# A change to a kernel

A Trainium2 kernel in raw Bass. Each change is traced through the code before it is run; then its result is given, and at the end why.

## The inputs

From the reference program:

~~~python
kernel_name = 'mk_flamingo_gated_d1_seqx_r8_d6c229'
~~~

The reference program's inputs, by name, type and shape:

~~~text
x: float32 [4, 256, 256]
ctx_2048: float32 [4, 256, 256]
g_xattn: float32 [1]
g_ffn: float32 [1]
L0_ffn_gate_w: float32 [8, 256]
L0_ffn_shared_gate_w: float32 [1, 256]
L0_ffn_wg: float32 [8, 176, 256]
L0_ffn_wu: float32 [8, 176, 256]
L0_ffn_wd: float32 [8, 256, 176]
L0_ffn_swg: float32 [704, 256]
L0_ffn_swu: float32 [704, 256]
L0_ffn_swd: float32 [256, 704]
~~~

## The kernel

This version passes the check below. Parts that the changes do not touch are left out, as marked.

~~~python
# ... lines 1 to 4 stand in the diff
B, S, D = 4, 256, 256
T = B * S
TILES = T // P
HALVES = 2
HT = TILES // HALVES
HN = HT * P
HB = B // HALVES
BT = S // P
KC = D // P
E, TOP = 8, 4
EI, SI = 176, 704
ROWS = E * EI + SI
FULL = ROWS // P
LAST = ROWS - FULL * P
UNITS = FULL + 1
MOE = E * EI // P
assert E * EI % P == 0
SHORT = UNITS - MOE - 1
# ... lines 23 to 29 stand in the diff
WC = GU + D
GUL = KC * P
LN_EPS = 1e-5
FP8_MAX, ACT_EPS, W_EPS = 448.0, 1e-4, 1e-6
EXP_BITS = 0x7F800000
SUBNORMAL = 2.0 ** -6
MAGIC = 1.5 * 2.0 ** 20
# ... lines 37 to 41 left out
def flamingo_gated_block(nc, xs, ctx_t, g_x, g_f, gate_t, w_full, w_last, out_t):
    rows_dram = nc.dram_tensor("rows_dram", (HALVES, G, HN), F32).ap()
    with ExitStack() as stack:
        def sb(name, shape, dt=F32):
            return stack.enter_context(nc.sbuf_tensor(name, shape, dt))
# ... lines 47 to 58 left out
        x1t = sb("x1t", [P, KC, T])
        h_hi = sb("h_hi", [P, KC, T], F32R)
        h_lo = sb("h_lo", [P, KC, T], F32R)
# ... lines 62 to 78 left out
        safe_c = sb("safe_c", [P, HALVES, CB])
        scl_c = sb("scl_c", [P, HALVES, CB])
        deq = sb("deq", [P, TILES, KC, 2])
# ... lines 82 to 93 stand in the diff
        earlier = sb("earlier", [P, E, E])
        rank = sb("rank", [P, HT, E])
        wsum = sb("wsum", [P, HT, 2])
        comb = sb("comb", [P, HT, G])
        comb_rows = sb("comb_rows", [G, HN])
        mix_b = sb("mix_b", [P, MOE, HN])
        sg_b = sb("sg_b", [P, HN])
        w_raw = sb("w_raw", [P, RING, WC])
        w_hi = sb("w_hi", [P, 2, WC], F32R)
        w_lo = sb("w_lo", [P, 2, WC], F32R)
        silu = sb("silu", [P, 2, HN])
        a_hi = sb("a_hi", [P, 2, HN], F32R)
        a_lo = sb("a_lo", [P, 2, HN], F32R)
# ... lines 107 to 112 stand in the diff
        OUT = bank[3:5]
        P0, P1, P2 = bank[5:8]
        BLK = (P0, P0)
        QT = (GATE, OUT[0], P1, P1)
        ATT = ((UP[0], UP[1]), (P1, P2), (P0, P2), (P0, P2))
        X1T = (OUT[1], P0, P1, P0)
        Y2T = (OUT[0], P1, P1, P2)
        LOGIT = (P0, P1)
        LOGIT_T = (P2, P0)
        COMBT = (P1, P2)
# ... lines 123 to 126 left out
        w_landed = [sem(f"w_landed{i}") for i in range(RING)]
# ... lines 128 to 132 left out
        tanh_done, gate_hi_done, gate_split = sem("tanh_done"), sem("gate_hi_done"), sem("gate_split")
# ... lines 134 to 139 left out
        logits_ready, logits_copied, logits_t = sem("logits_ready"), sem("logits_copied"), sem("logits_t")
        lg_ready, ex_in_ready, ex_ready = sem("lg_ready"), sem("ex_in_ready"), sem("ex_ready")
# ... lines 142 to 144 left out
        xq_ready, xqt_psum, xqt_ready = sem("xq_ready"), sem("xqt_psum"), sem("xqt_ready")
        att_ready, res0_ready = sem("att_ready"), sem("res0_ready")
        x1_ready, y2_ready = sem("x1_ready"), sem("y2_ready")
        var1_ready, rstd1_ready = sem("var1_ready"), sem("rstd1_ready")
        x1t_psum, x1t_copied = sem("x1t_psum"), sem("x1t_copied")
        y2t_psum, h_hi_done, h_lo_done = sem("y2t_psum"), sem("h_hi_done"), sem("h_lo_done")
# ... lines 151 to 154 left out
        a_hi_done, a_lo_done = sem("a_hi_done"), sem("a_lo_done")
        out_done, out_read, fin_done = sem("out_done"), sem("out_read"), sem("fin_done")
# ... lines 157 to 170 left out
        def _(sp):
            def load_x(b):
                sp.dma_start(x[:, tile_slice(b), :], xs[:, tile_slice(b), :]).then_inc(x_landed[b], 16)
            def load_w(n):
                c, slot = ORDER[n % UNITS], n % RING
                if n >= RING:
                    sp.wait_ge(d_lo_done, n - RING + 1)
                    sp.wait_ge(gu_lo_done, n - RING + 1)
                if c < FULL:
                    sp.dma_start(w_raw[:, slot, :], w_full[c]).then_inc(w_landed[slot], 16)
                else:
                    sp.dma_start(w_raw[:, slot, 0:GUL + D], w_last).then_inc(w_landed[slot], 16)
            def spread_rows(h):
# ... lines 184 to 186 left out
                if h == 1:
                    sp.wait_ge(out_read, 2)
                sp.dma_start(sg_b[:], rows_dram[h, E:G, :].to_broadcast((P, HN))).then_inc(sg_landed, 16)
# ... lines 190 to 198 left out
            sp.dma_start(gate_raw[:, :, 0:GP], gate_t).then_inc(gate_w_landed, 16)
            sp.dma_start(g_raw[:, 0:1], g_x.to_broadcast((P, 1))).then_inc(gates_landed, 16)
            sp.dma_start(g_raw[:, 1:2], g_f.to_broadcast((P, 1))).then_inc(gates_landed, 16)
            load_w(0)
            load_w(1)
            load_x(2)
# ... lines 205 to 220 stand in the diff
                sp.dma_start(out_t[k, :, HN:T], fin[:, k, :]).then_inc(stored, 16)
            sp.wait_ge(stored, 16 * HALVES * KC)
        @block.gpsimd
        def _(pool):
            nc.gpsimd.memzero(gate_raw[:]).then_inc(gate_zeroed, 1)
            nc.gpsimd.memset(eye[:], 0.0).then_inc(ident_filled, 1)
# ... lines 227 to 229 left out
            nc.gpsimd.affine_select(out=eye[:], in_=eye[:], compare_op=ALU.not_equal, fill=1.0, base=0,
                                    pattern=[[-1, P]], channel_multiplier=1).then_inc(ident_filled, 1)
            nc.gpsimd.memset(earlier[:], 0.0).then_inc(ident_filled, 1)
# ... lines 233 to 238 stand in the diff
                nc.gpsimd.tensor_tensor(root[:, b], ve[:, b], halves[:], ALU.pow).then_inc(root_ready, 1)
            def inverse_std1(b):
                pool.wait_ge(var1_ready, b + 1)
                nc.gpsimd.tensor_tensor(rstd1[:, tile_slice(b)], ve1[:, tile_slice(b)], halves[:, 0, :], ALU.pow)\
                    .then_inc(rstd1_ready, 1)
            def add_magic(b):
                pool.wait_ge(ctx_magic, b - HB + 1)
                val = cw[:, b].rearrange("p k n c -> p (k n c)")
                nc.gpsimd.tensor_tensor(val, val, ce[:, b].rearrange("p k n c -> p (k n c)"), ALU.add).then_inc(pool_did, 1)
            def subtract_magic(b):
                pool.wait_ge(pool_did, b - HB + 1)
                nc.gpsimd.tensor_tensor(cq[:, b].rearrange("p k c -> p (k c)"), cw[:, b].rearrange("p k n c -> p (k n c)"),
                                        ce[:, b].rearrange("p k n c -> p (k n c)"), ALU.subtract).then_inc(cq_ready[b], 1)
            def low_gu(n):
                cols = GUL if n % UNITS == SHORT else GU
                pool.wait_ge(gu_hi_done, n + 1)
                nc.gpsimd.tensor_tensor(w_lo[:, n % 2, 0:cols], w_raw[:, n % RING, 0:cols],
                                        w_hi[:, n % 2, 0:cols].bitcast(F32), ALU.subtract).then_inc(gu_lo_done, 1)
            def low_d(n):
                rows, at = (LAST, GUL) if n % UNITS == SHORT else (P, GU)
# ... lines 259 to 293 stand in the diff
        def _(a):
# ... lines 295 to 301 stand in the diff
                    last = nc.scalar.activation(xc[:, j].rearrange("p k c -> p (k c)"), x[:, j, :], ACT.Identity,
                                                bias=neg_mean[:, j:j + 1])
                last.then_inc(centred, 1)
            def scale_ctx(b):
                h, per = b // HB, 2 * KC
                a.wait_ge(ctx_scales, h + 1)
                for i in range(per):
                    at = (b % HB) * per + i
                    last = nc.scalar.activation(cw[:, b, i // 2, i % 2, :], cw[:, b, i // 2, i % 2, :], ACT.Copy,
                                                scale=scl_c[:, h, at:at + 1])
                last.then_inc(ctx_scaled, 1)
            def scale_x(b):
                a.wait_ge(mul_x_ready, b + 1)
                for j in tiles(b):
                    for k in range(KC):
                        last = nc.scalar.activation(xc[:, j, k, :], xc[:, j, k, :], ACT.Copy, scale=mul_x[:, j, k:k + 1])
                last.then_inc(x_scaled, 1)
            def copy_xqt(b):
                a.wait_ge(xqt_psum, b + 1)
                nc.scalar.activation(xqt[:, b], qt_view(b), ACT.Copy).then_inc(xqt_ready, 1)
            def residual0(b):
                a.wait_ge(att_ready, b + 1)
                a.wait_ge(deq_ready, b // HB + 1)
                for jj, j in enumerate(tiles(b)):
                    for n in range(2):
                        last = nc.scalar.activation(y2[:, j, n * P:(n + 1) * P], ATT[b][0][:, jj * D + n * P:jj * D + (n + 1) * P],
                                                    ACT.Copy, scale=deq[:, j, 0, n:n + 1])
                last.then_inc(res0_ready, 1)
            def copy_x1t(b):
                a.wait_ge(x1t_psum, b + 1)
                nc.scalar.activation(x1t[:, :, b * S:(b + 1) * S], X1T[b][:].rearrange("p (k t) -> p k t", k=KC), ACT.Copy)\
                    .then_inc(x1t_copied, 1)
            def high_h(b):
                a.wait_ge(y2t_psum, b + 1)
                nc.scalar.activation(h_hi[:, :, b * S:(b + 1) * S], Y2T[b][:].rearrange("p (k t) -> p k t", k=KC), ACT.Copy)\
# ... lines 337 to 349 stand in the diff
                    a.wait_ge(rows_stored, 16)
                nc.scalar.activation(comb_rows[:], COMBT[h][0:G, :], ACT.Copy).then_inc(rows_ready, 1)
            def high_gu(n):
                cols = GUL if n % UNITS == SHORT else GU
                a.wait_ge(w_landed[n % RING], 16 * (n // RING + 1))
                if n >= 2:
                    if (n - 2) % UNITS == SHORT:
                        a.wait_ge(gate_done, n - 1)
                    else:
# ... lines 359 to 366 stand in the diff
                a.wait_ge(gate_done, n + 1)
                if i < SHORT:
                    nc.scalar.activation(silu[:, n % 2, :], GATE[:], ACT.Silu).then_inc(silu_done, 1)
                elif i == SHORT:
                    nc.scalar.activation(silu[0:LAST, n % 2, :], GATE[0:LAST, :], ACT.Silu).then_inc(silu_done, 1)
                else:
                    nc.scalar.activation(GATE[:], GATE[:], ACT.Silu).then_inc(silu_done, 1)
            def high_a(n):
                rows = LAST if n % UNITS == SHORT else P
                a.wait_ge(act_done, n + 1)
                nc.scalar.activation(a_hi[0:rows, n % 2, :], UP[n % 2][0:rows, :], ACT.Copy).then_inc(a_hi_done, 1)
            def front(n):
                if n + 1 < 2 * UNITS:
                    high_gu(n + 1)
            def middle(n):
                silu_unit(n)
                high_d(n)
            def unit(n):
                front(n)
                middle(n)
                high_a(n)
# ... lines 388 to 391 left out
            nc.scalar.activation(g_tanh[:], g_raw[:], ACT.Tanh).then_inc(tanh_done, 1)
            scale_ctx(0)
            scale_x(1)
            scale_ctx(1)
# ... lines 396 to 485 stand in the diff
            steps = [0]
            def did(ins):
                steps[0] += 1
                ins.then_inc(dve_did, 1)
                return steps[0]
            def after(step):
                v.wait_ge(dve_did, step)
# ... lines 493 to 498 left out
            def moments(which, src, b):
                for j in tiles(b):
                    last = nc.vector.bn_stats(bn[:, which, j, :], src[:, j, :])
                after(did(last))
                for j in tiles(b):
                    last = nc.vector.bn_aggr(mv[:, which, j, :], bn[:, which, j, :])
# ... lines 505 to 517 left out
            def scales_ctx(h):
# ... lines 519 to 521 left out
                nc.vector.tensor_scalar(scl_c[:, h, :], scl_c[:, h, :], FP8_MAX, None, ALU.mult).then_inc(ctx_scales, 1)
# ... lines 523 to 543 left out
            def max_x(b):
                v.wait_ge(centred, b + 1)
                return did(nc.vector.tensor_reduce(amax_x[:, tile_slice(b), :], xc[:, tile_slice(b)],
                                                   op=ALU.max, axis=AX.X, apply_absolute_value=True))
# ... lines 548 to 555 left out
            def exponents_x(b):
                v.wait_ge(x_scaled, b + 1)
                flat = "p j k c -> p (j k c)"
                return did(exponents(xe[:, tile_slice(b)].rearrange(flat), xc[:, tile_slice(b)].rearrange(flat)))
            def magic_x(b, exponents_step):
                after(exponents_step)
                mag = xe[:, tile_slice(b)].rearrange("p j k c -> p (j k c)")
                return did(nc.vector.tensor_scalar(mag, mag, SUBNORMAL, MAGIC, ALU.max, ALU.mult))
            def round_x(b, magic_step):
                flat = "p j k c -> p (j k c)"
                val, mag = xc[:, tile_slice(b)].rearrange(flat), xe[:, tile_slice(b)].rearrange(flat)
                after(magic_step)
                after(did(nc.vector.tensor_tensor(val, val, mag, ALU.add)))
                nc.vector.tensor_tensor(xq[:, tile_slice(b)].rearrange(flat), val, mag, ALU.subtract).then_inc(xq_ready, 1)
            def dequant_scales(h):
# ... lines 571 to 583 left out
                last.then_inc(deq_ready, 1)
            def residual1(b):
                v.wait_ge(att_ready, b + 1)
                v.wait_ge(deq_ready, b // HB + 1)
                for jj, j in enumerate(tiles(b)):
                    for n in range(2):
                        ns = slice(n * P, (n + 1) * P)
                        last = nc.vector.scalar_tensor_tensor(x1[:, j, ns], ATT[b][1][:, jj * D + n * P:jj * D + (n + 1) * P],
# ... lines 592 to 598 left out
            def stats_x1(b):
                v.wait_ge(x1_ready, b + 1)
                moments(1, x1, b)
                nc.vector.tensor_scalar(ve1[:, tile_slice(b)], mv[:, 1, tile_slice(b), 1], LN_EPS, None, ALU.add)\
                    .then_inc(var1_ready, 1)
            def norm_x1(b):
                v.wait_ge(rstd1_ready, b + 1)
                for j in tiles(b):
                    last = nc.vector.tensor_scalar(y2[:, j, :], x1[:, j, :], mv[:, 1, j, 0:1], rstd1[:, j:j + 1],
                                                   ALU.subtract, ALU.mult)
                last.then_inc(y2_ready, 1)
            def low_h(b):
                ts = slice(b * S, (b + 1) * S)
# ... lines 612 to 621 stand in the diff
                v.wait_ge(lg_ready, h + 1)
                l = lg[:, :, 0:E]
                li = l.unsqueeze(3).to_broadcast((P, HT, E, E))
                lj = l.unsqueeze(2).to_broadcast((P, HT, E, E))
                maxed = did(nc.vector.tensor_reduce(lmax[:], l, op=ALU.max, axis=AX.X))
                equal = did(nc.vector.tensor_tensor(eq[:], lj, li, ALU.is_equal))
                after(maxed)
                nc.vector.tensor_tensor(ex_in[:, :, 0:E], l, lmax[:].unsqueeze(2).to_broadcast((P, HT, E)), ALU.subtract)
                nc.vector.tensor_scalar(ex_in[:, :, E:G], lg[:, :, E:G], -1.0, None, ALU.mult).then_inc(ex_in_ready, 1)
                nc.vector.tensor_tensor(gt[:], lj, li, ALU.is_gt)
                return equal
            def route_rank(equal):
                after(equal)
                after(did(nc.vector.tensor_tensor(eq[:], eq[:], earlier[:].unsqueeze(1).to_broadcast((P, HT, E, E)), ALU.mult)))
                after(did(nc.vector.tensor_tensor(gt[:], gt[:], eq[:], ALU.add)))
                return did(nc.vector.tensor_reduce(rank[:], gt[:], op=ALU.add, axis=AX.X))
            def route_weigh(h, ranked):
                after(ranked)
                v.wait_ge(ex_ready, h + 1)
# ... lines 641 to 648 left out
                nc.vector.tensor_copy(comb[:, :, E:G], wsum[:, :, 1:2]).then_inc(comb_done, 1)
            def mixed(n):
                c = ORDER[n % UNITS]
                v.wait_ge(silu_done, n + 1)
                v.wait_ge(mix_landed[c], 16 * len(SEGMENTS[c]) * (n // UNITS + 1))
                nc.vector.tensor_tensor(silu[:, n % 2, :], GATE[:], mix_b[:, c, :], ALU.mult).then_inc(mixed_done, 1)
            def gated(n):
                i = n % UNITS
                if i > SHORT:
                    v.wait_ge(mixed_done, mixes(n))
                else:
                    v.wait_ge(silu_done, n + 1)
                if i == SHORT:
                    if n >= 2:
                        v.wait_ge(a_lo_done, n - 1)
                    nc.vector.tensor_tensor(UP[n % 2][0:LAST, :], silu[0:LAST, n % 2, :], GATE[LAST:2 * LAST, :], ALU.mult)\
                        .then_inc(act_done, 1)
                else:
# ... lines 667 to 676 stand in the diff
                gated(n)
# ... lines 678 to 697 stand in the diff
            stats_x(0)
            max_ctx(0)
            scales_x(0, max_x(0))
# ... lines 701 to 712 left out
            round_x(1, mag_x1)
            exp_c1 = exponents_ctx(1)
            dequant_scales(0)
            mag_c1 = magic_ctx(1, exp_c1)
            round_ctx(1, mag_c1)
            residual_sum(0, residual1(0))
# ... lines 719 to 777 stand in the diff
            residual_sum(2, part_2)
            low_a(12)
            stats_x1(2)
            acts(13)
            norm_x1(2)
            low_a(13)
            part_3 = residual1(3)
            acts(14)
            residual_sum(3, part_3)
            low_a(14)
            stats_x1(3)
            acts(15)
# ... lines 790 to 818 stand in the diff
                pe.wait_ge(ctx_amax, HB * (h + 1))
                if h == 0:
                    pe.wait_ge(consts, 1)
                else:
                    pe.wait_ge(logits_copied, 1)
                nc.tensor.transpose(BLK[h][0:CB, 0:P], amax_c[:, h, :], eye[:]).then_inc(ctx_amax_t, 1)
# ... lines 825 to 828 left out
            def transpose_xq(b):
                pe.wait_ge(xq_ready, b + 1)
                if b == 2:
                    pe.wait_ge(rows_ready, 1)
                if b == 3:
                    pe.wait_ge(xqt_ready, 3)
                view = qt_view(b)
                for jj, j in enumerate(tiles(b)):
                    for k in range(KC):
                        last = nc.tensor.transpose(view[:, k, jj * P:(jj + 1) * P], xq[:, j, k, :], eye_b[:])
                last.then_inc(xqt_psum, 1)
            def attend(b):
# ... lines 841 to 847 left out
                for k in range(KC):
                    for jj in range(BT):
                        last = nc.tensor.matmul(ATT[b][k][:, jj * D:(jj + 1) * D], xqt[:, b, k, jj * P:(jj + 1) * P],
                                                cq[:, b, k, :], start=True, stop=True)
                last.then_inc(att_ready, 1)
            def transpose_tokens(b, src, dst, done):
                for k in range(KC):
                    for jj, j in enumerate(tiles(b)):
                        last = nc.tensor.transpose(dst[b][:, k * S + jj * P:k * S + (jj + 1) * P], src[:, j, k * P:(k + 1) * P], eye[:])
                last.then_inc(done, 1)
            def transpose_x1(b):
                pe.wait_ge(x1_ready, b + 1)
                if b == 2:
                    pe.wait_ge(xqt_ready, 4)
                transpose_tokens(b, x1, X1T, x1t_psum)
            def transpose_y2(b):
                pe.wait_ge(y2_ready, b + 1)
# ... lines 865 to 867 left out
            def three_passes(out, w, x_of, start, stop):
                blocks = len(w)
                for k in range(blocks):
                    for i, (a, b) in enumerate(((0, 0), (0, 1), (1, 0))):
                        last = nc.tensor.matmul(out, w[k][a], x_of[k][b], start=(start and k == 0 and i == 0),
                                                stop=(stop and k == blocks - 1 and i == 2))
                return last
            def tokens(h):
                ts = slice(h * HN, (h + 1) * HN)
# ... lines 877 to 894 stand in the diff
                for jj in range(HT):
                    last = nc.tensor.transpose(COMBT[h][0:G, jj * P:(jj + 1) * P], comb[:, jj, :], eye[:])
                last.then_inc(comb_psum, 1)
            def w_gu(n, which):
                at = which * KC * P
                return [(w_hi[:, n % 2, at + k * P:at + (k + 1) * P], w_lo[:, n % 2, at + k * P:at + (k + 1) * P])
                        for k in range(KC)]
            def keep_clock_up(count):
                for _ in range(count):
                    nc.tensor.matmul(GATE[:], eye_b[:], xqt[:, 0].rearrange("p k t -> p (k t)"), start=True, stop=True)
            def gate(n):
                h, i = n // UNITS, n % UNITS
                pe.wait_ge(gu_lo_done, n + 1)
                if i == 0:
                    pe.wait_ge(h_lo_done, HB * (h + 1))
# ... lines 910 to 917 left out
                three_passes(GATE[:], w_gu(n, 0), tokens(h), True, True).then_inc(gate_done, 1)
            def up(n):
                if n % UNITS == SHORT:
                    return
                if n >= 2:
                    pe.wait_ge(a_lo_done, n - 1)
# ... lines 924 to 942 stand in the diff
                gate(n)
                up(n)
                down(n - 1)
            ctx_block_max(0)
            ctx_spread_max(0)
            transpose_xq(0)
            attend(0)
            transpose_xq(1)
# ... lines 951 to 975 stand in the diff
            ctx_spread_max(1)
            up(6)
            down(5)
            unit(7)
            unit(8)
            gate(9)
# ... lines 982 to 997 stand in the diff
            transpose_y2(2)
            up(14)
            down(13)
            gate(15)
            transpose_x1(3)
            up(15)
            down(14)
            gate(16)
# ... lines 1006 to 1026 stand in the diff
    import numpy as np
    import concourse.bacc as bacc
    from concourse.bass_utils import run_bass_kernel_spmd
    a = {k: np.asarray(v) for k, v in inputs.items()}
    xs = np.ascontiguousarray(a["x"].reshape(TILES, P, D).transpose(1, 0, 2))
    ctx_t = np.ascontiguousarray(a["ctx_2048"].reshape(B, D, KC, P).transpose(3, 0, 2, 1))
    gate = np.concatenate([a["L0_ffn_gate_w"], a["L0_ffn_shared_gate_w"], np.zeros((GP - G, D), np.float32)])
    gate_t = np.ascontiguousarray(gate.reshape(GP, KC, P).transpose(2, 1, 0))
    gw = np.concatenate([a["L0_ffn_wg"].reshape(E * EI, D), a["L0_ffn_swg"]])
    uw = np.concatenate([a["L0_ffn_wu"].reshape(E * EI, D), a["L0_ffn_swu"]])
    dw = np.concatenate([a["L0_ffn_wd"].transpose(0, 2, 1).reshape(E * EI, D), a["L0_ffn_swd"].T])
    def cols(w, chunks, rows):
        return w.reshape(chunks, rows, KC, P).transpose(0, 3, 2, 1).reshape(chunks, P, KC * rows)
# ... lines 1040 to 1046 stand in the diff
              "w_full": w_full, "w_last": w_last}
    nc = bacc.Bacc("TRN2", target_bir_lowering=False, num_devices=1)
    args = [nc.dram_tensor(n, v.shape, mybir.dt.from_np(v.dtype), kind="ExternalInput").ap() for n, v in arrays.items()]
    out_t = nc.dram_tensor("out_t", (KC, P, T), F32, kind="ExternalOutput").ap()
# ... lines 1051 to 1054 left out
~~~

## The check

Each version is built for the chip and then run in the instruction-level simulator with its race detector on. The run must end, and the outputs must be finite and agree with the reference within bounds. A version can fail by a data race, a semaphore race, a deadlock, NaN or inf, wrong values, a read of memory that it has not written, or a refusal by the build. The simulator fills memory that was never written with NaN and refuses most reads of bytes that still belong to an earlier tile.

## Change 1, to the kernel above

~~~diff
--- before.py
+++ after.py
@@ -1,4 +1,5 @@
 from contextlib import ExitStack
+from math import e as EULER
 import concourse.bass as bass
 from concourse import mybir
 P = 128
@@ -23,7 +24,7 @@
 ORDER = [*range(MOE, UNITS), *range(MOE)]
 SEGMENTS = [[(e, max(e * EI - c * P, 0), min((e + 1) * EI - c * P, P)) for e in range(E)
              if e * EI < (c + 1) * P and (e + 1) * EI > c * P] for c in range(MOE)]
-RING = 6
+RING = 12
 G = E + 1
 GP = G + 1
 GU = 2 * KC * P
@@ -82,12 +83,12 @@
         g_raw = sb("g_raw", [P, 2])
         g_tanh = sb("g_tanh", [P, 2])
         gate_raw = sb("gate_raw", [P, KC, P])
-        gate_hi = sb("gate_hi", [P, KC, P], F32R)
-        gate_lo = sb("gate_lo", [P, KC, P], F32R)
-        lg_rows = sb("lg_rows", [GP, HN])
+        gate_hl = sb("gate_hl", [P, KC, P], F32R)
+        lg_rows = sb("lg_rows", [2 * GP, HN])
         lg = sb("lg", [P, HT, GP])
         lmax = sb("lmax", [P, HT])
         ex_in = sb("ex_in", [P, HT, G])
+        euler = sb("euler", [P, HT, G])
         ex = sb("ex", [P, HT, G])
         gt = sb("gt", [P, HT, E, E])
         eq = sb("eq", [P, HT, E, E])
@@ -107,6 +108,7 @@
         fin = sb("fin", [P, 2, HN])
         eye = sb("eye", [P, P])
         eye_b = sb("eye_b", [P, P], BF16)
+        fold = sb("fold", [2 * GP, GP])
         bank = [stack.enter_context(nc.psum_tensor(f"bank{i}", [P, HN], F32)) for i in range(8)]
         GATE = bank[0]
         UP = bank[1:3]
@@ -205,16 +207,17 @@
             load_x(3)
             for b in (2, 3):
                 sp.dma_start(cw[:, b], ctx_t[:, b]).then_inc(ctx_landed[b], 16)
-            for n in range(2, 9):
+            for n in range(2, RING):
                 load_w(n)
             spread_rows(0)
-            for n in range(9, 26):
+            for n in range(RING, RING + UNITS + 1):
                 load_w(n)
             for k in range(KC):
                 sp.wait_ge(fin_done, k + 1)
                 sp.dma_start(out_t[k, :, 0:HN], fin[:, k, :]).then_inc(stored, 16)
+            load_w(RING + UNITS + 1)
             spread_rows(1)
-            for n in range(26, 2 * UNITS):
+            for n in range(RING + UNITS + 2, 2 * UNITS):
                 load_w(n)
             for k in range(KC):
                 sp.wait_ge(fin_done, KC + k + 1)
@@ -233,6 +236,8 @@
             pool.wait_ge(ident_filled, 3)
             nc.gpsimd.affine_select(out=earlier[:], in_=earlier[:], compare_op=ALU.is_ge, fill=1.0, base=0,
                                     pattern=[[-1, E], [1, E]], channel_multiplier=0)
+            nc.gpsimd.tensor_tensor(fold[:], eye[0:2 * GP, 0:GP], eye[0:2 * GP, GP:2 * GP], ALU.add)
+            nc.gpsimd.memset(euler[:], EULER)
             nc.gpsimd.tensor_copy(eye_b[:], eye[:]).then_inc(consts, 1)
             def roots(b):
                 pool.wait_ge(var_ready, b + 1)
@@ -259,35 +264,56 @@
                 pool.wait_ge(d_hi_done, n + 1)
                 nc.gpsimd.tensor_tensor(w_lo[0:rows, n % 2, GU:WC], w_raw[0:rows, n % RING, at:at + D],
                                         w_hi[0:rows, n % 2, GU:WC].bitcast(F32), ALU.subtract).then_inc(d_lo_done, 1)
+            def low_gate_w():
+                pool.wait_ge(gate_hi_done, 1)
+                nc.gpsimd.tensor_tensor(gate_hl[:, :, GP:2 * GP], gate_raw[:, :, 0:GP], gate_hl[:, :, 0:GP].bitcast(F32),
+                                        ALU.subtract).then_inc(gate_split, 1)
+            def exp_router(h):
+                pool.wait_ge(ex_in_ready, h + 1)
+                nc.gpsimd.tensor_tensor(ex[:], euler[:], ex_in[:], ALU.pow).then_inc(ex_ready, 1)
             def weights(n):
                 low_gu(n + 1)
                 low_d(n)
             roots(0)
             roots(1)
+            pool.wait_ge(xq_ready, 2)
+            low_gate_w()
             low_gu(0)
             inverse_std1(0)
             inverse_std1(1)
+            pool.wait_ge(y2_ready, 2)
             weights(0)
+            exp_router(0)
             weights(1)
+            weights(2)
+            low_gu(4)
             roots(2)
-            weights(2)
-            weights(3)
+            low_d(3)
+            weights(4)
             roots(3)
-            for n in range(4, 8):
+            for n in range(5, 10):
                 weights(n)
             add_magic(2)
-            weights(8)
+            weights(10)
             subtract_magic(2)
-            weights(9)
+            weights(11)
             add_magic(3)
-            weights(10)
+            weights(12)
             subtract_magic(3)
-            weights(11)
+            low_gu(14)
             inverse_std1(2)
-            weights(12)
-            weights(13)
+            low_d(13)
+            weights(14)
+            low_gu(16)
             inverse_std1(3)
-            for n in range(14, 2 * UNITS - 1):
+            low_d(15)
+            weights(16)
+            weights(17)
+            weights(18)
+            low_gu(20)
+            exp_router(1)
+            low_d(19)
+            for n in range(20, 2 * UNITS - 1):
                 weights(n)
             low_d(2 * UNITS - 1)
         @block.scalar
@@ -295,7 +321,7 @@
             a.dma_start(x[:, 1:BT, :], xs[:, 1:BT, :]).then_inc(x_landed[0], 16)
             for b in range(HB):
                 a.dma_start(cw[:, b], ctx_t[:, b]).then_inc(ctx_landed[b], 16)
-            a.preload_act_table(ACT.Exp)
+            a.preload_act_table(ACT.Silu)
             def centre(b):
                 a.wait_ge(var_ready, b + 1)
                 for j in tiles(b):
@@ -337,13 +363,10 @@
                     .then_inc(h_hi_done, 1)
             def high_gate_w():
                 a.wait_ge(gate_w_landed, 16)
-                nc.scalar.activation(gate_hi[:], gate_raw[:], ACT.Copy).then_inc(gate_hi_done, 1)
+                nc.scalar.activation(gate_hl[:], gate_raw[:], ACT.Copy).then_inc(gate_hi_done, 1)
             def copy_logits(h):
                 a.wait_ge(logits_ready, h + 1)
-                nc.scalar.activation(lg_rows[:], LOGIT[h][0:GP, :], ACT.Copy).then_inc(logits_copied, 1)
-            def exp_router(h):
-                a.wait_ge(ex_in_ready, h + 1)
-                nc.scalar.activation(ex[:], ex_in[:], ACT.Exp).then_inc(ex_ready, 1)
+                nc.scalar.activation(lg_rows[:], LOGIT[h][0:2 * GP, :], ACT.Copy).then_inc(logits_copied, 1)
             def copy_comb(h):
                 a.wait_ge(comb_psum, h + 1)
                 if h == 1:
@@ -359,8 +382,8 @@
                         a.wait_ge(up_done, ups(n - 2))
                 nc.scalar.activation(w_hi[:, n % 2, 0:cols], w_raw[:, n % RING, 0:cols], ACT.Copy).then_inc(gu_hi_done, 1)
             def high_d(n):
-                rows, at = (LAST, GUL) if n % UNITS == SHORT else (P, GU)
-                nc.scalar.activation(w_hi[0:rows, n % 2, GU:WC], w_raw[0:rows, n % RING, at:at + D], ACT.Copy)\
+                at = GUL if n % UNITS == SHORT else GU
+                nc.scalar.activation(w_hi[:, n % 2, GU:WC], w_raw[:, n % RING, at:at + D], ACT.Copy)\
                     .then_inc(d_hi_done, 1)
             def silu_unit(n):
                 i = n % UNITS
@@ -396,90 +419,87 @@
             copy_xqt(0)
             high_gate_w()
             high_gu(0)
+            high_d(0)
+            high_gu(1)
             copy_xqt(1)
             residual0(0)
             residual0(1)
             copy_x1t(0)
+            copy_x1t(1)
             high_h(0)
-            copy_x1t(1)
             high_h(1)
-            unit(0)
-            front(1)
             copy_logits(0)
-            middle(1)
-            high_a(1)
-            front(2)
-            exp_router(0)
-            middle(2)
+            silu_unit(0)
+            high_a(0)
+            unit(1)
+            unit(2)
+            front(3)
+            copy_comb(0)
+            middle(3)
             centre(2)
-            high_a(2)
-            front(3)
-            middle(3)
             high_a(3)
             front(4)
+            middle(4)
             centre(3)
-            middle(4)
             high_a(4)
             front(5)
-            copy_comb(0)
             middle(5)
             scale_x(2)
             high_a(5)
             front(6)
             middle(6)
-            scale_ctx(2)
+            scale_x(3)
             high_a(6)
             front(7)
             middle(7)
-            scale_x(3)
+            scale_ctx(2)
             high_a(7)
             front(8)
             middle(8)
             scale_ctx(3)
             high_a(8)
             front(9)
+            middle(9)
             copy_xqt(2)
-            middle(9)
             high_a(9)
-            unit(10)
+            front(10)
+            middle(10)
+            copy_xqt(3)
+            high_a(10)
             front(11)
-            copy_xqt(3)
             middle(11)
             residual0(2)
             high_a(11)
             unit(12)
             front(13)
+            middle(13)
             copy_x1t(2)
-            middle(13)
             residual0(3)
             high_a(13)
             front(14)
+            middle(14)
             high_h(2)
-            middle(14)
             high_a(14)
             front(15)
+            middle(15)
             copy_x1t(3)
-            middle(15)
             high_a(15)
             front(16)
+            silu_unit(16)
             high_h(3)
-            middle(16)
+            high_d(16)
             high_a(16)
-            unit(17)
-            front(18)
+            front(17)
             copy_logits(1)
-            middle(18)
-            high_a(18)
-            front(19)
-            exp_router(1)
-            middle(19)
-            high_a(19)
-            unit(20)
-            front(21)
+            middle(17)
+            high_a(17)
+            unit(18)
+            unit(19)
+            front(20)
+            middle(20)
             copy_comb(1)
-            middle(21)
-            high_a(21)
-            for n in range(22, 2 * UNITS):
+            high_a(20)
+            for n in range(21, 2 * UNITS):
                 unit(n)
         @block.vector
         def _(v):
@@ -612,10 +632,6 @@
                 v.wait_ge(h_hi_done, b + 1)
                 nc.vector.tensor_tensor(h_lo[:, :, ts], Y2T[b][:].rearrange("p (k t) -> p k t", k=KC),
                                         h_hi[:, :, ts].bitcast(F32), ALU.subtract).then_inc(h_lo_done, 1)
-            def split_gate_w():
-                v.wait_ge(gate_hi_done, 1)
-                nc.vector.tensor_tensor(gate_lo[:], gate_raw[:], gate_hi[:].bitcast(F32), ALU.subtract)\
-                    .then_inc(gate_split, 1)
             def route_compare(h):
                 v.wait_ge(logits_t, h + 1)
                 nc.vector.tensor_copy(lg[:], LOGIT_T[h][:, 0:HT * GP].rearrange("p (j g) -> p j g", j=HT)).then_inc(lg_ready, 1)
@@ -667,10 +683,13 @@
                     v.wait_ge(up_done, ups(n))
                     nc.vector.tensor_tensor(UP[n % 2][:], silu[:, n % 2, :], UP[n % 2][:], ALU.mult).then_inc(act_done, 1)
             def low_a(n):
-                rows = LAST if n % UNITS == SHORT else P
                 v.wait_ge(a_hi_done, n + 1)
-                nc.vector.tensor_tensor(a_lo[0:rows, n % 2, :], UP[n % 2][0:rows, :], a_hi[0:rows, n % 2, :].bitcast(F32),
-                                        ALU.subtract).then_inc(a_lo_done, 1)
+                if n % UNITS == SHORT:
+                    nc.vector.tensor_tensor(a_hi[LAST:2 * LAST, n % 2, :], UP[n % 2][0:LAST, :],
+                                            a_hi[0:LAST, n % 2, :].bitcast(F32), ALU.subtract).then_inc(a_lo_done, 1)
+                else:
+                    nc.vector.tensor_tensor(a_lo[:, n % 2, :], UP[n % 2][:], a_hi[:, n % 2, :].bitcast(F32),
+                                            ALU.subtract).then_inc(a_lo_done, 1)
             def acts(n):
                 if n % UNITS > SHORT:
                     mixed(n)
@@ -678,20 +697,20 @@
             def unit(n):
                 acts(n)
                 low_a(n)
-            def add_shared(h):
+            def weigh_shared(h):
                 v.wait_ge(sg_landed, 16 * (h + 1))
                 if h == 1:
                     v.wait_ge(stored, 16 * KC)
                 for k in range(KC):
                     v.wait_ge(out_done, 2 * KC * h + k + 1)
                     nc.vector.tensor_tensor(fin[:, k, :], OUT[k][:], sg_b[:], ALU.mult).then_inc(out_read, 1)
+            def add_shared(h, k):
+                v.wait_ge(out_read, KC * h + k + 1)
+                xt = x1t[:, k, h * HN:(h + 1) * HN]
+                return did(nc.vector.scalar_tensor_tensor(xt, fin[:, k, :], g_tanh[:, 1:2], xt, ALU.mult, ALU.add))
+            def finish(h, added):
                 for k in range(KC):
-                    v.wait_ge(out_read, KC * h + k + 1)
-                    xt = x1t[:, k, h * HN:(h + 1) * HN]
-                    did(nc.vector.scalar_tensor_tensor(xt, fin[:, k, :], g_tanh[:, 1:2], xt, ALU.mult, ALU.add))
-            def finish(h, step):
-                after(step)
-                for k in range(KC):
+                    after(added[k])
                     v.wait_ge(out_done, 2 * KC * h + KC + k + 1)
                     nc.vector.scalar_tensor_tensor(fin[:, k, :], OUT[k][:], g_tanh[:, 1:2], x1t[:, k, h * HN:(h + 1) * HN],
                                                    ALU.mult, ALU.add).then_inc(fin_done, 1)
@@ -719,59 +738,60 @@
             part_1 = residual1(1)
             stats_x1(0)
             residual_sum(1, part_1)
+            stats_x1(1)
             norm_x1(0)
-            stats_x1(1)
-            split_gate_w()
             norm_x1(1)
             low_h(0)
             low_h(1)
-            unit(0)
+            equal_0 = route_compare(0)
+            acts(0)
+            low_a(0)
+            ranked_0 = route_rank(equal_0)
             acts(1)
+            route_weigh(0, ranked_0)
+            low_a(1)
+            acts(2)
+            low_a(2)
             stats_x(2)
-            low_a(1)
-            equal_0 = route_compare(0)
-            acts(2)
             max_ctx(2)
-            low_a(2)
-            ranked_0 = route_rank(equal_0)
             acts(3)
-            max_x_2 = max_x(2)
             low_a(3)
-            route_weigh(0, ranked_0)
             stats_x(3)
             acts(4)
+            low_a(4)
+            max_x_2 = max_x(2)
             max_ctx(3)
-            low_a(4)
             scales_x(2, max_x_2)
+            acts(5)
+            low_a(5)
             max_x_3 = max_x(3)
-            acts(5)
             block_max_ctx(1)
-            low_a(5)
             scales_x(3, max_x_3)
+            acts(6)
+            weigh_shared(0)
+            low_a(6)
             scales_ctx(1)
-            acts(6)
+            acts(7)
             exp_x2 = exponents_x(2)
-            add_shared(0)
-            low_a(6)
             mag_x2 = magic_x(2, exp_x2)
-            acts(7)
+            low_a(7)
+            exp_x3 = exponents_x(3)
+            mag_x3 = magic_x(3, exp_x3)
+            acts(8)
+            round_x(2, mag_x2)
+            low_a(8)
             exp_c2 = exponents_ctx(2)
-            low_a(7)
             magic_ctx(2, exp_c2)
-            round_x(2, mag_x2)
-            acts(8)
-            exp_x3 = exponents_x(3)
-            low_a(8)
-            mag_x3 = magic_x(3, exp_x3)
             acts(9)
+            round_x(3, mag_x3)
+            low_a(9)
             exp_c3 = exponents_ctx(3)
-            low_a(9)
             magic_ctx(3, exp_c3)
-            round_x(3, mag_x3)
             acts(10)
+            low_a(10)
             dequant_scales(1)
-            low_a(10)
             acts(11)
+            shared_0 = [add_shared(0, 0)]
             low_a(11)
             part_2 = residual1(2)
             acts(12)
@@ -790,29 +810,30 @@
             norm_x1(3)
             low_a(15)
             low_h(2)
-            acts(16)
+            mixed(16)
             low_h(3)
+            gated(16)
+            shared_0.append(add_shared(0, 1))
             low_a(16)
             acts(17)
             low_a(17)
-            finish(0, steps[0])
+            finish(0, shared_0)
             acts(18)
             low_a(18)
             equal_1 = route_compare(1)
+            ranked_1 = route_rank(equal_1)
             acts(19)
+            route_weigh(1, ranked_1)
             low_a(19)
-            ranked_1 = route_rank(equal_1)
-            acts(20)
-            low_a(20)
-            route_weigh(1, ranked_1)
-            for n in range(21, UNITS + SHORT + 1):
+            for n in range(20, UNITS + SHORT + 1):
                 unit(n)
             acts(UNITS + SHORT + 1)
-            add_shared(1)
+            weigh_shared(1)
             low_a(UNITS + SHORT + 1)
+            shared_1 = [add_shared(1, 0), add_shared(1, 1)]
             for n in range(UNITS + SHORT + 2, 2 * UNITS):
                 unit(n)
-            finish(1, steps[0])
+            finish(1, shared_1)
         @block.tensor
         def _(pe):
             def ctx_block_max(h):
@@ -877,18 +898,25 @@
                 return [(h_hi[:, k, ts], h_lo[:, k, ts]) for k in range(KC)]
             def router(h):
                 pe.wait_ge(gate_split, 1)
-                pe.wait_ge(h_lo_done, HB * (h + 1))
+                pe.wait_ge(h_hi_done, HB * (h + 1))
                 if h == 0:
                     pe.wait_ge(x1t_copied, 2)
-                three_passes(LOGIT[h][:], [(gate_hi[:, k, :], gate_lo[:, k, :]) for k in range(KC)], tokens(h), True, True)\
-                    .then_inc(logits_ready, 1)
+                else:
+                    pe.wait_ge(h_lo_done, HB * h + 1)
+                ts = slice(h * HN, (h + 1) * HN)
+                for k in range(KC):
+                    nc.tensor.matmul(LOGIT[h][:], gate_hl[:, k, :], h_hi[:, k, ts], start=(k == 0), stop=False)
+                pe.wait_ge(h_lo_done, HB * (h + 1))
+                for k in range(KC):
+                    last = nc.tensor.matmul(LOGIT[h][:], gate_hl[:, k, :], h_lo[:, k, ts], start=False, stop=(k == KC - 1))
+                last.then_inc(logits_ready, 1)
             def transpose_logits(h):
                 pe.wait_ge(logits_copied, h + 1)
                 if h == 1:
                     pe.wait_ge(x1t_copied, 4)
                 for jj in range(HT):
-                    last = nc.tensor.transpose(LOGIT_T[h][:, jj * GP:(jj + 1) * GP], lg_rows[:, jj * P:(jj + 1) * P],
-                                               eye[0:GP, 0:GP])
+                    last = nc.tensor.matmul(LOGIT_T[h][:, jj * GP:(jj + 1) * GP], lg_rows[:, jj * P:(jj + 1) * P], fold[:],
+                                            start=True, stop=True)
                 last.then_inc(logits_t, 1)
             def transpose_comb(h):
                 pe.wait_ge(comb_done, h + 1)
@@ -924,19 +952,28 @@
                 three_passes(UP[n % 2][:], w_gu(n, 1), tokens(n // UNITS), True, True).then_inc(up_done, 1)
             def down(n):
                 h, i = n // UNITS, n % UNITS
-                rows = LAST if i == SHORT else P
                 start, stop = i in (0, SHORT + 1), i in (SHORT, UNITS - 1)
                 pe.wait_ge(d_lo_done, n + 1)
-                pe.wait_ge(a_lo_done, n + 1)
                 if start:
                     if i == 0 and h == 1:
                         pe.wait_ge(fin_done, KC)
                     if i == SHORT + 1:
                         pe.wait_ge(out_read, KC * (h + 1))
+                cols = [slice(GU + k * P, GU + (k + 1) * P) for k in range(KC)]
+                if i == SHORT:
+                    pe.wait_ge(a_lo_done, n + 1)
+                    for k in range(KC):
+                        nc.tensor.matmul(OUT[k][:], w_hi[:, n % 2, cols[k]], a_hi[:, n % 2, :], start=start, stop=False)
+                        nc.tensor.matmul(OUT[k][:], w_lo[0:LAST, n % 2, cols[k]], a_hi[0:LAST, n % 2, :],
+                                         start=False, stop=stop).then_inc(out_done, 1)
+                    return
+                pe.wait_ge(a_hi_done, n + 1)
                 for k in range(KC):
-                    ks = slice(GU + k * P, GU + (k + 1) * P)
-                    last = three_passes(OUT[k][:], [(w_hi[0:rows, n % 2, ks], w_lo[0:rows, n % 2, ks])],
-                                        [(a_hi[0:rows, n % 2, :], a_lo[0:rows, n % 2, :])], start, stop)
+                    nc.tensor.matmul(OUT[k][:], w_hi[:, n % 2, cols[k]], a_hi[:, n % 2, :], start=start, stop=False)
+                    nc.tensor.matmul(OUT[k][:], w_lo[:, n % 2, cols[k]], a_hi[:, n % 2, :], start=False, stop=False)
+                pe.wait_ge(a_lo_done, n + 1)
+                for k in range(KC):
+                    last = nc.tensor.matmul(OUT[k][:], w_hi[:, n % 2, cols[k]], a_lo[:, n % 2, :], start=False, stop=stop)
                     if stop:
                         last.then_inc(out_done, 1)
             def unit(n):
@@ -951,25 +988,23 @@
             attend(1)
             keep_clock_up(9)
             transpose_x1(0)
+            keep_clock_up(4)
             transpose_x1(1)
+            keep_clock_up(2)
             transpose_y2(0)
-            keep_clock_up(9)
             transpose_y2(1)
-            keep_clock_up(3)
+            keep_clock_up(2)
+            router(0)
             gate(0)
+            transpose_logits(0)
             up(0)
-            router(0)
-            gate(1)
-            transpose_logits(0)
-            up(1)
-            down(0)
+            unit(1)
             unit(2)
+            transpose_comb(0)
             unit(3)
-            gate(4)
-            transpose_comb(0)
-            up(4)
-            down(3)
+            unit(4)
             gate(5)
+            up(5)
             ctx_block_max(1)
             down(4)
             gate(6)
@@ -982,16 +1017,18 @@
             transpose_xq(2)
             up(9)
             down(8)
-            unit(10)
+            gate(10)
+            transpose_xq(3)
+            up(10)
+            down(9)
             gate(11)
             attend(2)
-            transpose_xq(3)
             up(11)
             down(10)
             unit(12)
             gate(13)
+            transpose_x1(2)
             attend(3)
-            transpose_x1(2)
             up(13)
             down(12)
             gate(14)
@@ -1006,21 +1043,18 @@
             transpose_y2(3)
             up(16)
             down(15)
+            router(1)
             gate(17)
+            transpose_logits(1)
             up(17)
-            router(1)
             down(16)
-            gate(18)
-            transpose_logits(1)
-            up(18)
-            down(17)
+            unit(18)
             unit(19)
-            unit(20)
-            gate(21)
+            gate(20)
             transpose_comb(1)
-            up(21)
-            down(20)
-            for n in range(22, 2 * UNITS):
+            up(20)
+            down(19)
+            for n in range(21, 2 * UNITS):
                 unit(n)
             down(2 * UNITS - 1)
 def kernel(**inputs):
@@ -1040,7 +1074,7 @@
     cut = FULL * P
     w_full = np.ascontiguousarray(np.concatenate(
         [cols(gw[:cut], FULL, P), cols(uw[:cut], FULL, P), dw[:cut].reshape(FULL, P, D)], axis=2))
-    last_d = np.concatenate([dw[cut:], np.zeros((P - LAST, D), np.float32)])
+    last_d = np.concatenate([dw[cut:], dw[cut:]])
     w_last = np.ascontiguousarray(np.concatenate(
         [cols(np.concatenate([gw[cut:], uw[cut:]]), 1, 2 * LAST)[0], last_d], axis=1))
     arrays = {"xs": xs, "ctx_t": ctx_t, "g_x": a["g_xattn"], "g_f": a["g_ffn"], "gate_t": gate_t,
~~~

### Trace

1. Hunks in order.
- `EULER` import. `RING` 6→12 (`w_raw`, `w_landed`).
- `gate_hi`/`gate_lo` become `gate_hl`; `lg_rows` gets 20 rows; `euler` and `fold` are new.
- SP: loads 2..11, rows(0), 12..29, stores, 30, rows(1), 31..33.
- Pool: builds `fold` and `euler`, gains `low_gate_w` and `exp_router`, new order.
- ACT: preload Silu, `high_gate_w` into `gate_hl`, 20-row `copy_logits`, full-height `high_d`, new order.
- DVE: `split_gate_w` gone, short `low_a` writes `a_hi[64:128]`, `add_shared` split in two, new order.
- PE: `router`, `transpose_logits` and `down` rewritten, new order.
- Host: `last_d` repeats `dw[cut:]`.

2. Constants: UNITS=17, MOE=11, SHORT=5, LAST=64, GP=10, GU=512, WC=768, GUL=256. `w_raw` is 12*768*4 = 36864 bytes, up 18432. The large tiles that can be sized (nine of about 8 KiB, three bf16 of 4 KiB, `mix_b` 22 KiB, `w_raw` 36 KiB, splits, `silu`, `fin`) come to roughly 170 KiB. The Trainium skill's SBUF page gives about 208 KiB usable. Some declarations are left out, so this is an estimate, but the margin is wide.

3. Does a ring slot get reloaded too soon? `load_w(12)` waits `d_lo_done` 1 and `gu_lo_done` 1; both low passes follow ACT's reads of slot 0. `load_w(29)` waits for 18, i.e. unit 17; `load_w(33)` for 22. `w_landed` waits are 16*(n//12+1), and a slot's second load starts only after its first was consumed, so increments do not mix.

4. Can SP block? Loads 12..29 need nothing past `low_d(17)`. Then it waits `fin_done` 1 and 2 from `finish(0)`, which needs `down(16)` only. Load 30 needs `low_d(18)`; `spread_rows(1)` is needed first by `mixed(23)`. No cycle.

5. `fold` and `euler`: who orders their readers? Pool writes both before `tensor_copy(eye_b...)` with `consts`. Each core completes its own share in order, and the instruction's completion needs all cores, so `consts` covers them. PE passed `consts` in `ctx_block_max(0)`. Pool's read of `euler` follows `ex_in_ready`, reached through DVE, `logits_t` and PE's `consts`. The reads of `eye` follow `ident_filled` 3. `fold[p,g]` is 1 at p=g and p=g+10.

6. `gate_hl`: ACT copies the whole tile, columns 20..127 from the zeroed `gate_raw`; Pool then waits `gate_hi_done` and writes 10:20 with raw−hi. PE waits `gate_split`. Rows 0:10 of LOGIT hold hi·(h_hi+h_lo), rows 10:20 lo·(h_hi+h_lo). The matmul of `lg_rows` [20,128] with `fold` [20,10] adds them: correct, and richer than three passes by lo·lo. Four `start=True` outputs share a bank in disjoint columns. The PSUM page says start clears bits, not data, and nothing accumulates there.

7. `pow(e, ex_in)`: all operands are [P,4,9] fp32 in SBUF, legal on Pool. The base is positive, so no NaN. Rounding e costs about 3e-8 relative times the exponent.

8. Router banks. LOGIT[0]=P0 had X1T[1], closed by `x1t_copied` 2. LOGIT[1]=P1 had Y2T[2]: ACT's read closes on `h_hi_done` 4, DVE's on `h_lo_done` 3. The h_lo matmuls wait for 2 or 4. LOGIT_T[0]=P2 held ATT[1][1], read before `x1_ready` 2. LOGIT_T[1]=P0 waits `x1t_copied` 4. COMBT[0]=P1 follows `comb_done`, after `low_h(1)`; COMBT[1]=P2 follows `h_lo_done` 4.

9. Short unit n=5, slot 1. ACT fills `w_hi[:,1,GU:WC]` from 128 landed rows of w_last. `a_hi` rows 0:64 hold hi, 64:128 hold `UP - a_hi`. Both inputs start at partition 0, output at 64, legal for 64 lanes. The first matmul gives w_hi·hi + w_hi·lo because `last_d` repeats; the second adds w_lo·hi on 64 rows. All three products are present, none twice.

10. Is `a_hi[64:128,1]` still being read by `down(3)`? `low_a(5)` waits `a_hi_done` 6, from `act_done` 6, from `silu_done` 6, from `gate_done` 6; PE issues `down(3)` before `gate(5)`, and matmuls complete in order. For n=7 the overwrite follows `up_done` of unit 7, behind `down(5)`. `w_hi` in `high_d(5)` is covered alike. At n=22 the chain has the same form.

11. Ordinary `down`: the hi passes wait `a_hi_done` n+1, the third `a_lo_done` n+1. OUT banks at n=0 held X1T[0] and Y2T[0]; `act_done` 1 comes after DVE's `low_h(1)`, and `a_hi_done` 1 after ACT's reads. Counts of `out_done`: 1,2 at unit 5 and 3,4 at unit 16, matching `weigh_shared` and `finish`.

12. Start-up deadlock? Pool waits `xq_ready` 2, splits the gate, then `low_gu(0)`, rstd, `y2_ready` 2. DVE reaches `norm_x1(1)` with just the rstd values, which sit earlier in Pool. PE does router(0), gate(0), transpose_logits(0); ACT's `copy_logits(0)` precedes `silu_unit(0)`. DVE route_compare(0) feeds `exp_router(0)`, behind `weights(0)`, whose inputs `high_gu(1)` and `high_d(0)` ACT already issued. `route_weigh(0)` then has `ex_ready` before `low_a(1)`, which `down(1)` needs.

13. Pool coverage: low_gu 0,1,2,3,4,5.. and low_d 0,1,2,3,4.. each once, including the splits at 14, 16 and 20. ACT's high_d/high_gu likewise.

14. Middle trips. DVE `stats_x(2)` precedes acts(3), ACT `centre(2)` follows middle(3). `scales_x(2)` precedes acts(5), `scale_x(2)` follows middle(5). `scales_x(3)` precedes acts(6). `ctx_block_max(1)` waits `ctx_amax` 4, given before acts(5). `round_x(2)` precedes low_a(8), PE needs it after gate(9); `round_x(3)` precedes low_a(9), needed after gate(10). `attend(2)` needs `subtract_magic(2)` after weights(10), fed by unit 10. Lines 841-847 are left out, but `transpose_x1(2)` before `attend(3)` already waits `x1_ready` 3, so both ATT[2] banks have been read.

15. Late trips. `inverse_std1(2)` stands behind low_gu(14), fed by front(13); `inverse_std1(3)` behind low_gu(16), fed by front(15). `high_h(3)` precedes `low_h(3)`, then gated(16), whose up(16) follows transpose_y2(3). `exp_router(1)` is behind low_gu(20), from front(19), before high_a(19). `down(17)` waits `fin_done` 2, given before acts(18).

16. `fin`: `add_shared` returns its step, and `finish` runs `after(added[k])` before overwriting `fin[:,k]`. At h=1 `weigh_shared` waits `stored` 32, all of half 0. `ex`, `ex_in` and `lg_rows` reuse at h=1 is ordered by `ex_ready`, `ex_in_ready` and `logits_ready`.

17. Weighing: no fault appears. The riskiest new access is DVE's write of `a_hi[LAST:2*LAST]`, closed by `v.wait_ge(a_hi_done, n + 1)` through gate_done behind `down(n-2)`. Remaining doubt lies in left-out waits and the many reorderings. The forecast is a pass.

Verdict before the run: it passes the check (chance of passing: 87 in 100).

### Result

The version passed the check.

## Why change 1 passed

A near version failed with a data race:

~~~text
PsumBankConflict: PSUM bank conflict (core 0): PE WRITE(bank6) and the earlier DVE READ(bank6) both use PSUM bank 6, partitions 0-31, and nothing orders them: the earlier instruction is DVE instruction #203 and engine PE is only synchronized with DVE instructions through #202.
Prior Instruction I-1177 : DVE TensorTensor wait:S[h_hi_done]>=3 out=[dt.float32r@h_lo_set+512:[[2048, 128], [1024, 2], [1, 256]]] in=[dt.float32@bank6_set:[[512, 128], [1, 512]], dt.float32@h_hi_set+512:[[2048, 128], [1024, 2], [1, 256]]] op=AluOpType.subtract  update:S[h_lo_done]++1
[cut]
~~~

From that version to this one:

~~~diff
--- before.py
+++ after.py
@@ -902,4 +902,6 @@
                 if h == 0:
                     pe.wait_ge(x1t_copied, 2)
+                else:
+                    pe.wait_ge(h_lo_done, HB * h + 1)
                 ts = slice(h * HN, (h + 1) * HN)
                 for k in range(KC):
~~~

The easiest place to break was the rewritten `router`. The old version waited for `h_lo_done` at `HB * (h + 1)` before any write to `LOGIT[h]`. The new one first waits for `pe.wait_ge(h_hi_done, HB * (h + 1))` and, at h=1, for only part of `h_lo_done`, then issues the `h_hi` matmuls, and waits for the full `h_lo_done` afterwards.

For h=1, `LOGIT[1]` is `P1`, which is bank 6. `Y2T[2]` is the same bank, and DVE's `low_h(2)` reads it. ACT's `h_hi_done` says nothing about that read. The line that holds is `pe.wait_ge(h_lo_done, HB * h + 1)`, that is 3, the increment made by `low_h(2)`.

The near version lacks exactly this `else` branch. Its message names the pair: a PE write of bank 6 against DVE #203, the `TensorTensor` that waits `h_hi_done` 3 and increments `h_lo_done`. PE is synchronized with DVE only through #202. That is likely `low_a(15)`, which `down(15)` waits for and which stands just before `low_h(2)`.

The deciding rule is in the message: one bank and partitions, two engines, nothing ordering them. The PSUM page states the same by bank and quadrant. For h=0, `LOGIT[0]` is `P0`, last used by `X1T[1]`, and `x1t_copied` 2 covers it.

The trace in hindsight. Step 8 decided it: "ACT's read closes on `h_hi_done` 4, DVE's on `h_lo_done` 3" is the line whose absence fails in the near version. Step 17 ranked the `a_hi[LAST:2*LAST]` write as riskiest; step 10's chain through `gate_done` 6 does close it.

One step is false. Step 4 says `finish(0)` "needs `down(16)` only"; on the DVE queue it also stands behind `acts(17)` and `low_a(17)`, so it needs unit 17's gate and up. No cycle follows, since load 17 is among the loads issued earlier.

Step 2 (space) and step 14 (`attend`, whose waits are left out) rested on unseen lines. The pass settles the space, the queue orders and the short unit's packing in the simulator; a chip run is not run.

To carry over. When a wait is moved later so that the first matmuls start early, check every reader of the destination PSUM bank, not just the producers of the operands: here ACT's `h_hi_done` covered the operand, while DVE's `low_h(2)` still read bank 6.
